# Edge phase rescheduled: the front of the edge MLP runs one block ahead, with rotating hT and s1 slots and a new order on four engines

A Trainium2 kernel in raw Bass, reviewed for correctness before it was run.

## The reference

~~~python
import numpy as np
import jax
import jax.numpy as jnp
def _softmax(x, axis=-1):
    return jax.nn.softmax(x, axis=axis)
def _gelu(x):
    return jax.nn.gelu(x, approximate=True)
def _silu(x):
    return jax.nn.silu(x)
def _sigmoid(x):
    return jax.nn.sigmoid(x)
def _layernorm(x, axis=-1, eps=1e-05):
    m = jnp.mean(x, axis=axis, keepdims=True)
    v = jnp.var(x, axis=axis, keepdims=True)
    return (x - m) / jnp.sqrt(v + eps)
def _scatter_add(tgt, idx, src, axis=0):
    return tgt.at[idx].add(src)
def _segment_sum(src, seg, n):
    return jax.ops.segment_sum(src, seg, n)
kernel_name = 'mk_gnn_preln_d1_gnn_r64_c80b62'
def setup_inputs(seed: int=0):
    np.random.seed(seed)
    _w = jnp.asarray
    def _rec_inputs():
        import jax
        import jax.numpy as jnp
        _gk = jax.random.key(seed)
        x = -0.0008691 + 1 * jax.random.normal(jax.random.fold_in(_gk, 1), (50000, 128), jnp.float32)
        src = jax.random.randint(jax.random.fold_in(_gk, 2), (12500,), 0, 50000, jnp.int32)
        dst = jax.random.randint(jax.random.fold_in(_gk, 3), (12500,), 0, 50000, jnp.int32)
        _o = jnp.argsort(dst, stable=True)
        src = src[_o]
        dst = dst[_o]
        edge_attr_3 = 0.000463381 + 0.999898 * jax.random.normal(jax.random.fold_in(_gk, 12), (12500, 3), jnp.float32)
        edge_attr_32 = jax.random.uniform(jax.random.fold_in(_gk, 13), (12500, 32), jnp.float32, 0.0, 1)
        edge_attr_5 = 0.000898722 + 1.00012 * jax.random.normal(jax.random.fold_in(_gk, 14), (12500, 5), jnp.float32)
        return (x, src, dst, edge_attr_3, edge_attr_32, edge_attr_5)
    x, src, dst, edge_attr_3, edge_attr_32, edge_attr_5 = _rec_inputs()
    def _L0_gnn_setup():
        import jax, jax.numpy as jnp
        import numpy as np
        N_ATOMS, N_PAIRS, F_DIM, N_RBF = (10000, 4000, 128, 32)
        N_MLPS = 5
        def _silu(x):
            return x * jax.nn.sigmoid(x)
        def _resmlp(x, w1, b1, w2, b2, wout):
            h = x + jnp.dot(_silu(jnp.dot(_silu(x), w1) + b1), w2) + b2
            return jnp.dot(_silu(h), wout)
        key = jax.random.key(seed)
        ks = jax.random.split(key, 16)
        f_scale = F_DIM ** (-0.5)
        r_scale = N_RBF ** (-0.5)
        return {'x': jax.random.normal(ks[0], (N_ATOMS, F_DIM), dtype=jnp.float32), 'rbf': jax.random.uniform(ks[1], (N_PAIRS, N_RBF), dtype=jnp.float32), 'pij': jax.random.normal(ks[2], (N_PAIRS, 3), dtype=jnp.float32), 'dij': jax.random.normal(ks[3], (N_PAIRS, 5), dtype=jnp.float32), 'w_rs': jax.random.normal(ks[4], (N_RBF, F_DIM), dtype=jnp.float32) * r_scale, 'w_rp': jax.random.normal(ks[5], (N_RBF, F_DIM), dtype=jnp.float32) * r_scale, 'w_rd': jax.random.normal(ks[6], (N_RBF, F_DIM), dtype=jnp.float32) * r_scale, 'w_pp': jax.random.normal(ks[7], (F_DIM, 2 * F_DIM), dtype=jnp.float32) * f_scale, 'w_pd': jax.random.normal(ks[8], (F_DIM, 2 * F_DIM), dtype=jnp.float32) * f_scale, 'res_w1': jax.random.normal(ks[9], (N_MLPS, F_DIM, F_DIM), dtype=jnp.float32) * f_scale, 'res_b1': jnp.zeros((N_MLPS, F_DIM), dtype=jnp.float32), 'res_w2': jax.random.normal(ks[10], (N_MLPS, F_DIM, F_DIM), dtype=jnp.float32) * f_scale, 'res_b2': jnp.zeros((N_MLPS, F_DIM), dtype=jnp.float32), 'res_wout': jax.random.normal(ks[11], (N_MLPS, F_DIM, F_DIM), dtype=jnp.float32) * f_scale, 'idx_i': jnp.sort(jax.random.randint(ks[12], (N_PAIRS,), 0, N_ATOMS, dtype=jnp.int32)), 'idx_j': jax.random.randint(ks[13], (N_PAIRS,), 0, N_ATOMS, dtype=jnp.int32)}
    _L0_gnn_all = _L0_gnn_setup()
    _L0_gnn_in = {k: v for k, v in _L0_gnn_all.items() if k in ('w_rs', 'w_rp', 'w_rd', 'w_pp', 'w_pd', 'res_w1', 'res_b1', 'res_w2', 'res_b2', 'res_wout')}
    del _L0_gnn_all
    return {'x': x, 'src': src, 'dst': dst, 'edge_attr_3': edge_attr_3, 'edge_attr_32': edge_attr_32, 'edge_attr_5': edge_attr_5, 'L0_gnn_w_rs': _L0_gnn_in['w_rs'], 'L0_gnn_w_rp': _L0_gnn_in['w_rp'], 'L0_gnn_w_rd': _L0_gnn_in['w_rd'], 'L0_gnn_w_pp': _L0_gnn_in['w_pp'], 'L0_gnn_w_pd': _L0_gnn_in['w_pd'], 'L0_gnn_res_w1': _L0_gnn_in['res_w1'], 'L0_gnn_res_b1': _L0_gnn_in['res_b1'], 'L0_gnn_res_w2': _L0_gnn_in['res_w2'], 'L0_gnn_res_b2': _L0_gnn_in['res_b2'], 'L0_gnn_res_wout': _L0_gnn_in['res_wout']}
def reference(x, src, dst, edge_attr_3, edge_attr_32, edge_attr_5, L0_gnn_w_rs, L0_gnn_w_rp, L0_gnn_w_rd, L0_gnn_w_pp, L0_gnn_w_pd, L0_gnn_res_w1, L0_gnn_res_b1, L0_gnn_res_w2, L0_gnn_res_b2, L0_gnn_res_wout):
    import jax
    import jax.numpy as jnp
    def _L0_gnn_ref(x, rbf, pij, dij, w_rs, w_rp, w_rd, w_pp, w_pd, res_w1, res_b1, res_w2, res_b2, res_wout, idx_i, idx_j):
        import jax, jax.numpy as jnp
        import numpy as np
        N_ATOMS, N_PAIRS, F_DIM, N_RBF = (10000, 4000, 128, 32)
        N_MLPS = 5
        def _silu(x):
            return x * jax.nn.sigmoid(x)
        def _resmlp(x, w1, b1, w2, b2, wout):
            h = x + jnp.dot(_silu(jnp.dot(_silu(x), w1) + b1), w2) + b2
            return jnp.dot(_silu(h), wout)
        n = x.shape[0]
        gs = jnp.dot(rbf, w_rs)
        gp = jnp.dot(rbf, w_rp)[:, None, :] * pij[:, :, None]
        gd = jnp.dot(rbf, w_rd)[:, None, :] * dij[:, :, None]
        xx = _resmlp(x, res_w1[0], res_b1[0], res_w2[0], res_b2[0], res_wout[0])
        xs = _resmlp(x, res_w1[1], res_b1[1], res_w2[1], res_b2[1], res_wout[1])[idx_j]
        xp = _resmlp(x, res_w1[2], res_b1[2], res_w2[2], res_b2[2], res_wout[2])[idx_j]
        xd = _resmlp(x, res_w1[3], res_b1[3], res_w2[3], res_b2[3], res_wout[3])[idx_j]
        s = xx + jax.ops.segment_sum(gs * xs, idx_i, num_segments=n)
        p = jax.ops.segment_sum(gp * xp[:, None, :], idx_i, num_segments=n)
        d = jax.ops.segment_sum(gd * xd[:, None, :], idx_i, num_segments=n)
        pa, pb = jnp.split(jnp.dot(p, w_pp), 2, axis=-1)
        da, db = jnp.split(jnp.dot(d, w_pd), 2, axis=-1)
        y = s + (pa * pb).sum(-2) + (da * db).sum(-2)
        return _resmlp(y, res_w1[4], res_b1[4], res_w2[4], res_b2[4], res_wout[4])
    h = jnp.maximum(_layernorm(x, axis=-1), 0.0)
    x = x + _L0_gnn_ref(h, edge_attr_32, edge_attr_3, edge_attr_5, L0_gnn_w_rs, L0_gnn_w_rp, L0_gnn_w_rd, L0_gnn_w_pp, L0_gnn_w_pd, L0_gnn_res_w1, L0_gnn_res_b1, L0_gnn_res_w2, L0_gnn_res_b2, L0_gnn_res_wout, src, dst)
    return x
_drawn_inputs = setup_inputs
def setup_inputs(seed=0):
    import zlib
    import numpy as np
    out = dict(_drawn_inputs(seed))
    spreads = {'L0_gnn_res_b1': (0.0, 0.1), 'L0_gnn_res_b2': (0.0, 0.1)}
    factors = {}
    for name, (base, spread) in spreads.items():
        noise = np.random.default_rng([zlib.crc32(name.encode()), seed]).standard_normal(out[name].shape)
        drawn = base * np.exp(spread * noise) if base else spread * noise
        out[name] = jnp.asarray(drawn.astype(out[name].dtype))
    for name, factor in factors.items():
        out[name] = (out[name] * factor).astype(out[name].dtype)
    return out
~~~

## The kernel before

This version passed the check below.

Parts that the change does not touch are left out, as marked.

~~~python
import concourse.bass as bass
from concourse import mybir
from contextlib import ExitStack
class Step:
    def __init__(self, i, c, unroll, total):
        if isinstance(i, int):
            i, c = 0, i * unroll + c
        self.i, self.c, self.unroll, self.total = i, c, unroll, total
        self.peeled = isinstance(i, int)
        self.part = self.done = self.place = None
    def live(self, lag=0):
        return not self.peeled or 0 <= self.c - lag < self.total
    def has(self, lag):
        return not self.peeled or self.c - lag >= 0
    def n(self, lag=0):
        return self.i * self.unroll + (self.c - lag)
    def slot(self, lag=0):
        return (self.c - lag) % self.unroll
    def uses(self, lag=0):
        return self.i + (self.c - lag) // self.unroll + 1
def alone(eng, passed):
    eng.sem_inc(passed, 1)
# ... lines 23 to 45 left out
def gnn_kernel(nc, x, src, dst, attr3, attr32, attr5, w_rs, w_rp, w_rd, w_pp, w_pd,
               w1, b1, w2, b2, wout, out):
    fp32, i32, bf16 = mybir.dt.float32, mybir.dt.int32, mybir.dt.bfloat16
    ALU = mybir.AluOpType
    ACT = mybir.ActivationFunctionType
    AX = mybir.AxisListType
    P = 128
    N, F = x.shape
    E = src.shape[0]
    NRBF, NP3, ND5, NMLP = attr32.shape[1], attr3.shape[1], attr5.shape[1], w1.shape[0]
    EPS = 1e-5
    TB = 4
    BLOCK = TB * P
    NB = -(-N // BLOCK)
    PICKS = (3, 2, 3, 2)
    PER = sum(PICKS)
    SORT_ITERATIONS = -(-E // (P * PER))
    T = SORT_ITERATIONS * PER
    SORT_PARTS = [1, SORT_ITERATIONS - 1, 1, SORT_ITERATIONS]
    BURST = PER
    FULL_P = E // T
    assert T <= 256
    REST = E - FULL_P * T
    V = 5
    R = P - V
    G = -(-(-(-E // R)) // TB)
    ROWS = G * TB * R
    C_P, C_ONE, C_RBF_A, C_D = 0, V, 2 * V, 32
    C_RBF_B = C_D + V
    NRBF_A = C_D - C_RBF_A
    KT = C_RBF_B + NRBF - NRBF_A
    W = 2 + KT
    SRC_ROWS = max(ROWS + 2, P * T + 1)
    PAD = N
    LOW = 256
    xb_view = lambda row, dram: dram[row, :].rearrange("(p t) f -> p t f", t=TB)
    ctx = ExitStack()
    with ctx:
        def sb(name, shape, dt=fp32):
            return ctx.enter_context(nc.sbuf_tensor(name, shape, dt))
        def sem(name):
            return ctx.enter_context(nc.semaphore(name))
        by_low = nc.dram_tensor("edges_by_low", [P * T, W], fp32, kind="Internal").ap()
        by_src = nc.dram_tensor("edges_by_src", [SRC_ROWS, W], fp32, kind="Internal").ap()
        ysum = nc.dram_tensor("node_sums", [N + P, F], fp32, kind="Internal").ap()
# ... lines 91 to 110 left out
        psum = [ctx.enter_context(nc.psum_tensor(f"bank{i}", [P, 512], fp32)) for i in range(8)]
# ... lines 112 to 125 left out
        def psb(name, shape, dt=fp32):
            return own.enter_context(nc.sbuf_tensor(name, shape, dt))
        def psem(name):
            return own.enter_context(nc.semaphore(name))
# ... lines 130 to 398 left out
        def node_phase(final, sort=None):
            m = NMLP - 1 if final else 0
            name = "f_" if final else "n_"
            LAG = 4
            AHEAD = 4
            with ExitStack() as own:
                def psem(nm):
                    return own.enter_context(nc.semaphore(name + nm))
# ... lines 407 to 415 left out
                with nc.Block() as block:
# ... lines 417 to 475 left out
                    def _(dve):
# ... lines 477 to 499 left out
                        def body(k):
# ... lines 501 to 530 left out
                            elif k.live(3):
# ... lines 532 to 536 left out
                                nc.vector.tensor_tensor(rowout[:, q, :, :].rearrange("p t f -> p (t f)"), psum[3][:, :],
                                                        xin[:, q, :, :].rearrange("p t f -> p (t f)"), ALU.add).then_inc(row_done, 1)
                        beside = sort.vector if sort else None
                        steps(dve, body, beside)
                    @block.scalar
                    def _(act):
                        def relu(k):
                            if k.live():
                                s = k.slot()
                                act.wait_ge(xT_done, k.n(-1))
                                if k.has(4):
                                    act.wait_ge(h2_done, k.n(3))
                                nc.scalar.activation(hT[:, s, :], psum[0][:, :], ACT.Relu).then_inc(hT_done, 1)
                        def silu1(k):
                            if k.live():
                                s = k.slot()
                                act.wait_ge(hT_done, k.n(-1))
                                if k.has(4):
                                    act.wait_ge(a_done, k.n(3))
                                nc.scalar.activation(s1[:, s, :], hT[:, s, :], ACT.Silu).then_inc(s1_done, 1)
                        def silu2(k):
                            if k.live(1):
                                s = k.slot(1)
                                act.wait_ge(a_done, k.n(0))
                                if k.has(5):
                                    act.wait_ge(b_done, k.n(4))
                                nc.scalar.activation(s2[:, s, :], psum[1][:, :], ACT.Silu, bias=b1_sb[:, m:m + 1]).then_inc(s2_done, 1)
                        def silu3(k, lag):
                            if k.live(lag):
                                s = k.slot(lag)
                                act.wait_ge(h2_done, k.n(lag - 1))
                                if k.has(lag + 4):
                                    act.wait_ge(o_done, k.n(lag + 3))
                                nc.scalar.activation(s3[:, s, :], h2[:, s, :], ACT.Silu).then_inc(s3_done, 1)
                        def rows_out(k):
                            if k.live(LAG):
                                s = k.slot(LAG)
                                act.wait_ge(o_done, k.n(LAG - 1))
                                if k.has(LAG + 4):
                                    act.wait_ge(stored[s], k.uses(LAG + 4) * 16)
                                nc.scalar.copy(rowout[:, s, :, :].rearrange("p t f -> p (t f)"), psum[3][:, :]).then_inc(row_done, 1)
                        def body(k):
                            if final:
# ... lines 580 to 596 left out
                    def _(pe):
                        def body(k):
                            if k.live():
                                s = k.slot()
                                if final:
                                    pe.wait_ge(y_in[s], k.uses() * 16)
                                else:
                                    pe.wait_ge(norm_done, k.n(-1))
                                if k.has(1):
                                    pe.wait_ge(hT_done, k.n(0))
                                for j in range(TB):
                                    last = nc.tensor.transpose(psum[0][:, j * P:(j + 1) * P], (yin if final else xn)[:, s, j, :], ident[:, :])
                                last.then_inc(xT_done, 1)
                            if sort:
                                beside(k, 0)
                            if k.live(1):
                                s = k.slot(1)
                                pe.wait_ge(s1_done, k.n(0))
                                if k.has(2):
                                    pe.wait_ge(s2_done, k.n(1))
                                nc.tensor.matmul(psum[1][:, :], w1_sb[:, m, :], s1[:, s, :], start=True, stop=True).then_inc(a_done, 1)
                            if sort:
                                beside(k, 1)
                            if k.live(2):
                                s = k.slot(2)
                                pe.wait_ge(s2_done, k.n(1))
                                if k.has(3):
                                    pe.wait_ge(h2_done, k.n(2))
                                nc.tensor.matmul(psum[2][:, :], w2_sb[:, m, :], s2[:, s, :], start=True, stop=True).then_inc(b_done, 1)
                            if k.live(3):
                                s = k.slot(3)
# ... lines 628 to 642 left out
def edge_phase(nc, env):
    fp32, i32 = mybir.dt.float32, mybir.dt.int32
    ALU = mybir.AluOpType
    ACT = mybir.ActivationFunctionType
    P, F, TB, V, R, G, KT, W, BLOCK, EPS = (env[n] for n in ("P", "F", "TB", "V", "R", "G", "KT", "W", "BLOCK", "EPS"))
# ... lines 648 to 654 left out
    MLP = (2, 3, 1)
    C_ONE, C_P, C_D, C_RBF_B = (env[n] for n in ("C_ONE", "C_P", "C_D", "C_RBF_B"))
    U = 3
# ... lines 658 to 668 left out
    AB = sb("AB", [P, 2, 4, F])
# ... lines 670 to 674 left out
    HT_AT_G, BANK_A, BANK_B, BANK_O, BANK_AB, BANK_SEG, BANK_C, BANK_TU = psum
    SRC_T, GRAM, S_CARRY = BANK_SEG[:, 0:P], BANK_SEG[:, P:3 * P], BANK_SEG[0:V, 3 * P:4 * P]
    BANK_T, BANK_U = BANK_TU[:, 0:2 * F], BANK_TU[:, 3 * F:4 * F]
    def tiles(dram_rows):
        return dram_rows.rearrange("(t r) w -> r t w", r=R)
    with ExitStack() as own:
        def sem(nm):
            return own.enter_context(nc.semaphore("e_" + nm))
# ... lines 683 to 696 left out
        def steps(eng, body):
            run_steps(eng, body, U, G, U + 1, 2, 1)
        def nm(k, lag, m, plus=0):
            return k.n(lag) * 3 + (m + plus)
        def nt(k, j, plus=0):
            return k.n(1) * TB + (j + plus)
        def first_tile(k, j, back):
            return k.peeled and (k.c - 1) * TB + j - back < 0
        def previous(k, j):
            return k.live(1 if j else 2)
        with nc.Block() as block:
            @block.sync
            def _(sp):
                sp.wait_ge(nxt_clear, 1)
                def load(k, lag):
# ... lines 712 to 714 left out
                    if k.has(lag + U):
# ... lines 716 to 718 left out
                        alone(sp, passed)
                        sp.wait_ge(x_in[s], k.uses(lag + U) * 64)
                        alone(sp, passed)
                    start = k.n(lag) * (TB * R)
                    sp.dma_start(er[V:P, s, :, :], tiles(by_src[bass.ds(start + 1, TB * R), :])).then_inc(rows_in[s], 16)
                    sp.dma_start(er[0:V, s, :, :], tiles(by_src[bass.ds(start, TB * R), :])[0].partition_broadcast(V)).then_inc(rows_in[s], 16)
                    with nc.allow_non_contiguous_dma(reason="one word of each row"):
                        sp.dma_start(nxt[V:P, s, :], tiles(by_src[bass.ds(start + 2, TB * R), 0:1])[:, :, 0].bitcast(i32),
                                     allow_slow_non_contiguous=True).then_inc(rows_in[s], 16)
                def body(k):
                    if k.peeled and k.c == 0:
# ... lines 730 to 733 left out
            def _(pool):
                nc.gpsimd.memset(nxt[:, :, :], 0).then_inc(nxt_clear, 1)
                def carry_rows(k, lag):
                    if not k.live(lag):
                        return
                    s = k.slot(lag)
                    pool.wait_ge(rows_in[s], k.uses(lag) * 48)
                    alone(pool, passed)
                    nc.gpsimd.tensor_copy(er[0:V, s, :, 2:2 + C_RBF_B], unit[:, :, :]).then_inc(unit_done, 1)
                def gather(k, lag, tiles):
                    if not k.live(lag):
                        return
                    s = k.slot(lag)
                    if k.has(lag + U) and tiles[0] == 0:
                        pool.wait_ge(norm_done, k.n(lag + U - 1))
                        alone(pool, passed)
                    for j in tiles:
                        nc.gpsimd.indirect_dma_start(
                            out=xg[:, s, j, :], out_offset=None, in_=x,
                            in_offset=bass.IndirectOffsetOnAxis(ap=er[:, s, j, 1:2].bitcast(i32), axis=0)).then_inc(x_in[s], 16)
                def scale(k, lag):
                    if k.live(lag):
                        s = k.slot(lag)
                        pool.wait_ge(mv_done, k.n(lag - 1))
                        alone(pool, passed)
                        nc.gpsimd.tensor_scalar(ve[:, s, :], mv[:, s, :, 1], EPS, None, ALU.add).then_inc(ve_done, 1)
                        pool.wait_ge(ve_done, k.n(lag - 1))
                        nc.gpsimd.tensor_tensor(rstd[:, s, :], ve[:, s, :], neghalf[:, :], ALU.pow).then_inc(rstd_done, 1)
                def add_row(k, j):
                    if previous(k, j):
                        b, s = (j - 1) % TB, k.slot(1 if j else 2)
                        pool.wait_ge(u_done, nt(k, j))
                        if not first_tile(k, j, 2):
                            pool.wait_ge(added[(j - 2) % TB], (k.n(0) if j > 1 else k.n(1)) * 16)
                        alone(pool, passed)
                        nc.gpsimd.indirect_dma_start(
                            out=ysum, out_offset=bass.IndirectOffsetOnAxis(ap=row_i[:, s, b:b + 1], axis=0),
                            in_=urow[:, b, 0, :], in_offset=None, compute_op=ALU.add).then_inc(added[b], 16)
                def body(k):
                    if k.peeled and k.c == 0:
                        carry_rows(k, 0)
                        gather(k, 0, range(TB))
                        scale(k, 0)
                    for j in range(TB):
                        add_row(k, j)
                        if k.live(1):
                            s = k.slot(1)
                            pool.wait_ge(prod_done, nt(k, j, 1))
                            if not first_tile(k, j, 2):
                                pool.wait_ge(u_ps, nt(k, j, -1))
                            nc.gpsimd.tensor_tensor(allsum[:, j % 2, 0, :], prod[:, j % 2, 0, :], prod[:, j % 2, 1, :], ALU.add).then_inc(sum1_done, 1)
                            pool.wait_ge(sum1_done, nt(k, j, 1))
                            pool.wait_ge(ms_done, nt(k, j, 1))
                            nc.gpsimd.tensor_tensor(allsum[:, j % 2, 1, :], allsum[:, j % 2, 0, :], msg[:, s, j, :], ALU.add).then_inc(sum_done, 1)
                        if j == 0:
                            carry_rows(k, -1)
                        if j < 2:
                            gather(k, -1, (2 * j, 2 * j + 1))
                        if j == 2:
                            scale(k, -1)
                steps(pool, body)
                for j in range(TB):
                    pool.wait_ge(added[j], 16 * G)
            @block.vector
            def _(dve):
                def indices(k, lag):
                    if not k.live(lag):
                        return
                    s = k.slot(lag)
                    n = k.n(lag - 1)
                    dve.wait_ge(rows_in[s], k.uses(lag) * 48)
                    if k.has(lag + U):
                        dve.wait_ge(seg_ps, k.n(lag + U - 1) * TB)
                        dve.wait_ge(added[TB - 1], k.n(lag + U - 1) * 16)
                    nc.vector.tensor_copy(srcf[:, s, :], er[:, s, :, 0].bitcast(i32))
# ... lines 809 to 814 left out
                    dve.wait_ge(idx_b, n)
                    nc.vector.tensor_scalar(row_i[:, s, :], nxtf[:, s, :], trash[:, 0:1], None, ALU.add).then_inc(row_done, 1)
                def stats_of(k, lag):
                    if k.live(lag):
                        s = k.slot(lag)
                        dve.wait_ge(x_in[s], k.uses(lag) * 64)
                        for j in range(TB):
                            last = nc.vector.bn_stats(stats[:, s, j, :], xg[:, s, j, :])
# ... lines 823 to 828 left out
                def normalise(k, lag):
                    if k.live(lag):
                        s = k.slot(lag)
                        dve.wait_ge(rstd_done, k.n(lag - 1))
                        if k.has(lag + U):
                            dve.wait_ge(xT_done, k.n(lag + U - 1))
                        for j in range(TB):
                            last = nc.vector.tensor_scalar(xn[:, s, j, :], xg[:, s, j, :], mv[:, s, j, 0:1],
                                                           rstd[:, s, j:j + 1], ALU.subtract, ALU.mult)
                        last.then_inc(norm_done, 1)
                def residual(k, m):
                    if k.live():
                        dve.wait_ge(b_done, nm(k, 0, m, 1))
                        if k.has(1):
                            dve.wait_ge(s3_done, nm(k, 1, m, 1))
                        nc.vector.scalar_tensor_tensor(out=h2[:, m, :], in0=BANK_B[:, :], scalar=b2_sb[:, MLP[m]:MLP[m] + 1],
                                                       in1=hT[:, 0, :], op0=ALU.add, op1=ALU.add).then_inc(h2_done, 1)
                def message(k, m):
                    if k.live():
                        s = k.slot()
                        dve.wait_ge(o_done, nm(k, 0, m, 1))
                        dve.wait_ge(gate_done, nm(k, 0, m, 1))
                        if k.has(U):
                            dve.wait_ge(ab_ps if m < 2 else sum_done, k.n(U - 1) * TB)
                            if m == 2:
                                dve.wait_ge(c_done, k.n(U - 1) * TB)
                        dest = mT[:, s, m, :] if m < 2 else msg[:, s, :, :].rearrange("p t f -> p (t f)")
                        nc.vector.tensor_tensor(dest, BANK_O[:, :], gate[:, m, :], ALU.mult).then_inc(msg_done, 1)
                def seg_masks(k, j):
                    if k.live(1):
                        s, q = k.slot(1), j % 2
                        dve.wait_ge(seg_ps, nt(k, j, 1))
                        if not first_tile(k, j, 2):
                            dve.wait_ge(u_ps, nt(k, j, -1))
                            dve.wait_ge(t_done, nt(k, j, -1))
                            dve.wait_ge(c_done, nt(k, j, -1))
                        nc.vector.tensor_scalar(same[:, q, :], SRC_T, srcf[:, s, j:j + 1], None, ALU.is_equal).then_inc(same_done, 1)
                        dve.wait_ge(same_done, nt(k, j, 1))
                        nc.vector.tensor_tensor(gram[:, q, :, :], GRAM.rearrange("p (a b) -> p a b", a=2),
                                                same[:, q, :].unsqueeze(1).to_broadcast([P, 2, P]), ALU.mult).then_inc(gram_done, 1)
                        nc.vector.tensor_scalar(last_w[:, q, :], er[:, s, j, 2:2 + C_RBF_B], same[:, q, P - 1:P], None, ALU.mult).then_inc(lastw_done, 1)
                def seg_carry(k, j):
                    if k.live(1):
                        s = k.slot(1)
                        dve.wait_ge(msg_done, k.n(0) * 3)
                        if first_tile(k, j, 1):
                            nc.vector.tensor_copy(msg[0:V, s, j, :], zeros[0:V, 0:F]).then_inc(ms_done, 1)
                        else:
                            dve.wait_ge(c_done, nt(k, j, 0))
                            nc.vector.tensor_copy(msg[0:V, s, j, :], S_CARRY).then_inc(ms_done, 1)
                def seg_prod(k, j):
                    if k.live(1):
                        q = j % 2
                        dve.wait_ge(t_done, nt(k, j, 1))
                        dve.wait_ge(ab_carried, nt(k, j, 1))
                        if not first_tile(k, j, 2):
                            dve.wait_ge(sum1_done, nt(k, j, -1))
                        nc.vector.tensor_tensor(prod[:, q, :, :], BANK_T.rearrange("p (a b) -> p a b", a=2),
                                                AB[:, q, :, :].rearrange("p (a b) f -> p a b f", b=2)[:, :, 0, :], ALU.mult).then_inc(prod_done, 1)
                def body(k):
                    if k.peeled and k.c == 0:
                        indices(k, 0)
                        stats_of(k, 0)
                        normalise(k, 0)
                    seg_carry(k, 0)
                    if k.live():
                        dve.wait_ge(xT_done, k.n(-1))
                        if k.has(1):
                            dve.wait_ge(s1_done, k.n(0))
                        nc.vector.tensor_scalar_max(hT[:, 0, :], HT_AT_G[:, :], 0.0).then_inc(hT_done, 1)
                    seg_masks(k, 0)
                    indices(k, -1)
                    seg_prod(k, 0)
                    seg_carry(k, 1)
                    seg_masks(k, 1)
                    residual(k, 0)
                    seg_carry(k, 2)
                    seg_prod(k, 1)
                    residual(k, 1)
                    message(k, 0)
                    seg_masks(k, 2)
                    stats_of(k, -1)
                    residual(k, 2)
                    seg_carry(k, 3)
                    seg_prod(k, 2)
                    message(k, 1)
                    normalise(k, -1)
                    seg_masks(k, 3)
                    message(k, 2)
                    seg_prod(k, 3)
                steps(dve, body)
            @block.scalar
            def _(act):
                def silu1(k):
                    if k.live():
                        act.wait_ge(hT_done, k.n(-1))
                        if k.has(1):
                            act.wait_ge(a_done, nm(k, 1, 2, 1))
                        nc.scalar.activation(s1[:, 0, :], hT[:, 0, :], ACT.Silu).then_inc(s1_done, 1)
                def silu2(k, m):
                    if k.live():
                        act.wait_ge(a_done, nm(k, 0, m, 1))
                        if k.has(1):
                            act.wait_ge(b_done, nm(k, 1, m, 1))
                        nc.scalar.activation(s2[:, m, :], BANK_A[:, :], ACT.Silu, bias=b1_sb[:, MLP[m]:MLP[m] + 1]).then_inc(s2_done, 1)
                def silu3(k, m):
                    if k.live():
                        act.wait_ge(h2_done, nm(k, 0, m, 1))
                        if k.has(1):
                            act.wait_ge(o_done, nm(k, 1, m, 1))
                        nc.scalar.activation(s3[:, m, :], h2[:, m, :], ACT.Silu).then_inc(s3_done, 1)
                def edges_T(k):
                    if k.live():
                        act.wait_ge(eT_ps, k.n(-1))
                        if k.has(U):
                            act.wait_ge(seg_ps, k.n(U - 1) * TB)
                        nc.scalar.copy(eT[:, k.slot(), :], HT_AT_G[0:KT, :]).then_inc(eT_done, 1)
                def gates(k, m):
                    if k.live():
                        act.wait_ge(g_ps, nm(k, 0, m, 1))
                        if k.has(1):
                            act.wait_ge(msg_done, nm(k, 1, m, 1))
                        nc.scalar.copy(gate[:, m, :], HT_AT_G[:, :]).then_inc(gate_done, 1)
                def halves(k, j):
                    if k.live(1):
                        q = j % 2
                        act.wait_ge(ab_ps, nt(k, j, 1))
                        if not first_tile(k, j, 2):
                            act.wait_ge(c_done, nt(k, j, -1))
                            act.wait_ge(t_done, nt(k, j, -1))
                            act.wait_ge(prod_done, nt(k, j, -1))
                        flat = AB[:, q, :, :].rearrange("p a f -> p (a f)")
                        nc.scalar.copy(flat, BANK_AB[:, :]).then_inc(ab_done, 1)
                        act.wait_ge(ab_done, nt(k, j, 1))
                        if first_tile(k, j, 1):
                            nc.scalar.copy(flat[0:V, :], zeros[0:V, :]).then_inc(ab_carried, 1)
                        else:
                            act.wait_ge(c_done, nt(k, j, 0))
                            nc.scalar.copy(flat[0:V, :], BANK_C[0:V, :]).then_inc(ab_carried, 1)
                def sums_out(k, j):
                    if previous(k, j):
                        b = (j - 1) % TB
                        act.wait_ge(u_ps, nt(k, j))
                        if not first_tile(k, j, TB + 1):
                            act.wait_ge(added[b], (k.n(1) if j else k.n(2)) * 16)
                        nc.scalar.copy(urow[:, b, 0, :], BANK_U).then_inc(u_done, 1)
                def body(k):
                    halves(k, 0)
                    silu1(k)
                    sums_out(k, 0)
                    edges_T(k)
                    silu2(k, 0)
                    gates(k, 0)
                    silu2(k, 1)
                    halves(k, 1)
                    silu3(k, 0)
                    sums_out(k, 1)
                    silu2(k, 2)
                    gates(k, 1)
                    silu3(k, 1)
                    halves(k, 2)
                    sums_out(k, 2)
                    silu3(k, 2)
                    gates(k, 2)
                    halves(k, 3)
                    sums_out(k, 3)
                steps(act, body)
            @block.tensor
            def _(pe):
                def rows_T(k):
                    if k.live():
                        pe.wait_ge(norm_done, k.n(-1))
                        if k.has(1):
                            pe.wait_ge(gate_done, nm(k, 1, 2, 1))
                        for j in range(TB):
                            last = nc.tensor.transpose(HT_AT_G[:, j * P:(j + 1) * P], xn[:, k.slot(), j, :], ident[:, :])
                        last.then_inc(xT_done, 1)
                def edges_T(k):
                    if k.live():
                        pe.wait_ge(unit_done, k.n(-1))
                        pe.wait_ge(rows_in[k.slot()], k.uses() * 48)
                        pe.wait_ge(hT_done, k.n(-1))
                        alone(pe, passed)
                        for j in range(TB):
                            last = nc.tensor.transpose(HT_AT_G[0:KT, j * P:(j + 1) * P], er[:, k.slot(), j, 2:W], ident[:, :])
                        last.then_inc(eT_ps, 1)
                def up(k, m):
                    if k.live():
                        pe.wait_ge(s1_done, k.n(-1))
                        if m or k.has(1):
                            pe.wait_ge(s2_done, nm(k, 0, m, 0))
                        nc.tensor.matmul(BANK_A[:, :], w1_sb[:, MLP[m], :], s1[:, 0, :], start=True, stop=True).then_inc(a_done, 1)
                def down(k, m):
                    if k.live():
                        pe.wait_ge(s2_done, nm(k, 0, m, 1))
                        if m or k.has(1):
                            pe.wait_ge(h2_done, nm(k, 0, m, 0))
                        nc.tensor.matmul(BANK_B[:, :], w2_sb[:, MLP[m], :], s2[:, m, :], start=True, stop=True).then_inc(b_done, 1)
                def gates(k, m):
                    if k.live():
                        pe.wait_ge(eT_done, k.n(-1))
                        if m:
                            pe.wait_ge(gate_done, nm(k, 0, m, 0))
                        if m < 2:
                            last = nc.tensor.matmul(HT_AT_G[:, :], wr_sb[:, m, :], eT[:, k.slot(), :], start=True, stop=True)
# ... lines 1034 to 1036 left out
                        last.then_inc(g_ps, 1)
                def outp(k, m):
                    if k.live():
                        pe.wait_ge(s3_done, nm(k, 0, m, 1))
                        if m or k.has(1):
                            pe.wait_ge(msg_done, nm(k, 0, m, 0))
                        if m < 2:
                            last = nc.tensor.matmul(BANK_O[:, :], wo_sb[:, MLP[m], :], s3[:, m, :], start=True, stop=True)
# ... lines 1045 to 1047 left out
                        last.then_inc(o_done, 1)
                def seg(k, j):
                    if k.live(1):
                        s, cols = k.slot(1), slice(j * P, (j + 1) * P)
                        pe.wait_ge(row_done, k.n(0))
                        if not first_tile(k, j, 1):
                            pe.wait_ge(gram_done, nt(k, j))
                        pe.wait_ge(ms_done, nt(k, j, 1))
                        nc.tensor.matmul(GRAM[:, 0:P], eT[C_P:C_P + V, s, cols], eT[C_P:C_P + V, s, cols], start=True, stop=True).then_inc(gram3_ps, 1)
                        nc.tensor.transpose(SRC_T, srcf[:, s, j:j + 1].to_broadcast([P, P]), ident[:, :])
                        pe.wait_ge(gram3_ps, nt(k, j, 1))
                        nc.tensor.matmul(GRAM[:, P:2 * P], eT[C_D:C_D + V, s, cols], eT[C_D:C_D + V, s, cols], start=True, stop=True).then_inc(seg_ps, 1)
                def halves(k, j):
                    if k.live(1):
                        s, cols = k.slot(1), slice(j * P, (j + 1) * P)
                        pe.wait_ge(msg_done, nm(k, 1, 1, 1))
                        if not first_tile(k, j, 1):
                            pe.wait_ge(ab_done, nt(k, j, 0))
                        nc.tensor.matmul(BANK_AB[:, 0:2 * F], mT[:, s, 0, cols], wpp_sb[:, :], start=True, stop=True)
                        nc.tensor.matmul(BANK_AB[:, 2 * F:4 * F], mT[:, s, 1, cols], wpd_sb[:, :], start=True, stop=True).then_inc(ab_ps, 1)
                def carry(k, j):
                    if k.live(1):
                        s, q = k.slot(1), j % 2
                        pe.wait_ge(lastw_done, nt(k, j, 1))
                        pe.wait_ge(ab_carried, nt(k, j, 1))
                        pe.wait_ge(ms_done, nt(k, j, 1))
                        flat = AB[:, q, :, :].rearrange("p a f -> p (a f)")
                        nc.tensor.matmul(BANK_C[0:V, 0:2 * F], last_w[:, q, C_P:C_P + V], flat[:, 0:2 * F], start=True, stop=True)
                        nc.tensor.matmul(BANK_C[0:V, 2 * F:4 * F], last_w[:, q, C_D:C_D + V], flat[:, 2 * F:4 * F], start=True, stop=True)
                        nc.tensor.matmul(S_CARRY, last_w[:, q, C_ONE:C_ONE + V], msg[:, s, j, :], start=True, stop=True).then_inc(c_done, 1)
                def inner(k, j):
                    if k.live(1):
                        q = j % 2
                        pe.wait_ge(gram_done, nt(k, j, 1))
                        if not first_tile(k, j, 1):
                            pe.wait_ge(u_done, nt(k, j))
                        nc.tensor.matmul(BANK_T[:, 0:F], gram[:, q, 0, :], AB[:, q, 1, :], start=True, stop=True)
                        nc.tensor.matmul(BANK_T[:, F:2 * F], gram[:, q, 1, :], AB[:, q, 3, :], start=True, stop=True).then_inc(t_done, 1)
                def sums(k, j):
                    if previous(k, j):
                        q = (j - 1) % 2
                        pe.wait_ge(sum_done, nt(k, j))
                        nc.tensor.matmul(BANK_U, same[:, q, :], allsum[:, q, 1, :], start=True, stop=True).then_inc(u_ps, 1)
                def body(k):
                    rows_T(k)
                    seg(k, 0)
                    halves(k, 0)
                    sums(k, 0)
                    edges_T(k)
                    up(k, 0)
                    carry(k, 0)
                    inner(k, 0)
                    gates(k, 0)
                    up(k, 1)
                    seg(k, 1)
                    halves(k, 1)
                    down(k, 0)
                    sums(k, 1)
                    up(k, 2)
                    carry(k, 1)
                    inner(k, 1)
                    gates(k, 1)
                    down(k, 1)
                    outp(k, 0)
                    seg(k, 2)
                    halves(k, 2)
                    sums(k, 2)
                    down(k, 2)
                    carry(k, 2)
                    inner(k, 2)
                    outp(k, 1)
                    gates(k, 2)
                    seg(k, 3)
                    halves(k, 3)
                    sums(k, 3)
                    outp(k, 2)
                    carry(k, 3)
                    inner(k, 3)
                steps(pe, body)
_PRE = "L0_gnn_"
_INS = ["x", "src", "dst", "edge_attr_3", "edge_attr_32", "edge_attr_5"] + [
    _PRE + n for n in ("w_rs", "w_rp", "w_rd", "w_pp", "w_pd", "res_w1", "res_b1", "res_w2", "res_b2", "res_wout")]
def kernel(**inputs):
    import numpy as _np
    import concourse.bacc as _bacc
    from concourse import mybir as _mybir
    from concourse.bass_utils import run_bass_kernel_spmd as _run
    nc = _bacc.Bacc("TRN2", target_bir_lowering=False, num_devices=1)
    arrays, args = {}, []
    for name in _INS:
        a = _np.ascontiguousarray(inputs[name])
        arrays[f"in_{name}_dram"] = a
        args.append(nc.dram_tensor(f"in_{name}_dram", a.shape, _mybir.dt.from_np(a.dtype), kind="ExternalInput").ap())
    out = nc.dram_tensor("out_0_dram", inputs["x"].shape, _mybir.dt.float32, kind="ExternalOutput").ap()
# ... lines 1142 to 1145 left out
~~~

## The change

The edge phase should lose less time at the start of each step. Transposing the normalised rows, the ReLU, the first SiLU and the edge-feature transpose for block k+1 therefore run at the end of step k, and a prologue at step 0 handles block 0. `hT` and `s1` rotate over `k.slot()` so that a block's residual and up-projections can still read them while the next block's are written. Pool issues its carry rows and gathers earlier, and the VectorE, ScalarE and TensorE bodies are interleaved anew around the four-tile segment chain.

~~~diff
--- before.py
+++ after.py
@@ -768,30 +768,35 @@
                         alone(pool, passed)
                         nc.gpsimd.indirect_dma_start(
                             out=ysum, out_offset=bass.IndirectOffsetOnAxis(ap=row_i[:, s, b:b + 1], axis=0),
                             in_=urow[:, b, 0, :], in_offset=None, compute_op=ALU.add).then_inc(added[b], 16)
+                def all_sums(k, j):
+                    if k.live(1):
+                        s = k.slot(1)
+                        pool.wait_ge(prod_done, nt(k, j, 1))
+                        if not first_tile(k, j, 2):
+                            pool.wait_ge(u_ps, nt(k, j, -1))
+                        nc.gpsimd.tensor_tensor(allsum[:, j % 2, 0, :], prod[:, j % 2, 0, :], prod[:, j % 2, 1, :], ALU.add).then_inc(sum1_done, 1)
+                        pool.wait_ge(sum1_done, nt(k, j, 1))
+                        pool.wait_ge(ms_done, nt(k, j, 1))
+                        nc.gpsimd.tensor_tensor(allsum[:, j % 2, 1, :], allsum[:, j % 2, 0, :], msg[:, s, j, :], ALU.add).then_inc(sum_done, 1)
                 def body(k):
                     if k.peeled and k.c == 0:
                         carry_rows(k, 0)
                         gather(k, 0, range(TB))
                         scale(k, 0)
-                    for j in range(TB):
-                        add_row(k, j)
-                        if k.live(1):
-                            s = k.slot(1)
-                            pool.wait_ge(prod_done, nt(k, j, 1))
-                            if not first_tile(k, j, 2):
-                                pool.wait_ge(u_ps, nt(k, j, -1))
-                            nc.gpsimd.tensor_tensor(allsum[:, j % 2, 0, :], prod[:, j % 2, 0, :], prod[:, j % 2, 1, :], ALU.add).then_inc(sum1_done, 1)
-                            pool.wait_ge(sum1_done, nt(k, j, 1))
-                            pool.wait_ge(ms_done, nt(k, j, 1))
-                            nc.gpsimd.tensor_tensor(allsum[:, j % 2, 1, :], allsum[:, j % 2, 0, :], msg[:, s, j, :], ALU.add).then_inc(sum_done, 1)
-                        if j == 0:
-                            carry_rows(k, -1)
-                        if j < 2:
-                            gather(k, -1, (2 * j, 2 * j + 1))
-                        if j == 2:
-                            scale(k, -1)
+                    carry_rows(k, -1)
+                    gather(k, -1, (0, 1))
+                    add_row(k, 0)
+                    all_sums(k, 0)
+                    gather(k, -1, (2, 3))
+                    add_row(k, 1)
+                    all_sums(k, 1)
+                    scale(k, -1)
+                    add_row(k, 2)
+                    all_sums(k, 2)
+                    add_row(k, 3)
+                    all_sums(k, 3)
                 steps(pool, body)
                 for j in range(TB):
                     pool.wait_ge(added[j], 16 * G)
             @block.vector
@@ -841,9 +846,9 @@
                         dve.wait_ge(b_done, nm(k, 0, m, 1))
                         if k.has(1):
                             dve.wait_ge(s3_done, nm(k, 1, m, 1))
                         nc.vector.scalar_tensor_tensor(out=h2[:, m, :], in0=BANK_B[:, :], scalar=b2_sb[:, MLP[m]:MLP[m] + 1],
-                                                       in1=hT[:, 0, :], op0=ALU.add, op1=ALU.add).then_inc(h2_done, 1)
+                                                       in1=hT[:, k.slot(), :], op0=ALU.add, op1=ALU.add).then_inc(h2_done, 1)
                 def message(k, m):
                     if k.live():
                         s = k.slot()
                         dve.wait_ge(o_done, nm(k, 0, m, 1))
@@ -884,48 +889,51 @@
                         if not first_tile(k, j, 2):
                             dve.wait_ge(sum1_done, nt(k, j, -1))
                         nc.vector.tensor_tensor(prod[:, q, :, :], BANK_T.rearrange("p (a b) -> p a b", a=2),
                                                 AB[:, q, :, :].rearrange("p (a b) f -> p a b f", b=2)[:, :, 0, :], ALU.mult).then_inc(prod_done, 1)
+                def rectify(k, lag):
+                    if k.live(lag):
+                        dve.wait_ge(xT_done, k.n(lag - 1))
+                        if k.has(lag + U):
+                            dve.wait_ge(s1_done, k.n(lag + U - 1))
+                        nc.vector.tensor_scalar_max(hT[:, k.slot(lag), :], HT_AT_G[:, :], 0.0).then_inc(hT_done, 1)
                 def body(k):
                     if k.peeled and k.c == 0:
                         indices(k, 0)
                         stats_of(k, 0)
                         normalise(k, 0)
+                        rectify(k, 0)
                     seg_carry(k, 0)
-                    if k.live():
-                        dve.wait_ge(xT_done, k.n(-1))
-                        if k.has(1):
-                            dve.wait_ge(s1_done, k.n(0))
-                        nc.vector.tensor_scalar_max(hT[:, 0, :], HT_AT_G[:, :], 0.0).then_inc(hT_done, 1)
                     seg_masks(k, 0)
+                    seg_carry(k, 1)
+                    seg_prod(k, 0)
                     indices(k, -1)
-                    seg_prod(k, 0)
-                    seg_carry(k, 1)
                     seg_masks(k, 1)
                     residual(k, 0)
                     seg_carry(k, 2)
                     seg_prod(k, 1)
+                    stats_of(k, -1)
+                    seg_masks(k, 2)
                     residual(k, 1)
                     message(k, 0)
-                    seg_masks(k, 2)
-                    stats_of(k, -1)
-                    residual(k, 2)
                     seg_carry(k, 3)
                     seg_prod(k, 2)
-                    message(k, 1)
                     normalise(k, -1)
                     seg_masks(k, 3)
+                    residual(k, 2)
+                    message(k, 1)
+                    rectify(k, -1)
+                    seg_prod(k, 3)
                     message(k, 2)
-                    seg_prod(k, 3)
                 steps(dve, body)
             @block.scalar
             def _(act):
-                def silu1(k):
-                    if k.live():
-                        act.wait_ge(hT_done, k.n(-1))
-                        if k.has(1):
-                            act.wait_ge(a_done, nm(k, 1, 2, 1))
-                        nc.scalar.activation(s1[:, 0, :], hT[:, 0, :], ACT.Silu).then_inc(s1_done, 1)
+                def silu1(k, lag):
+                    if k.live(lag):
+                        act.wait_ge(hT_done, k.n(lag - 1))
+                        if k.has(lag + U):
+                            act.wait_ge(a_done, nm(k, lag + U, 2, 1))
+                        nc.scalar.activation(s1[:, k.slot(lag), :], hT[:, k.slot(lag), :], ACT.Silu).then_inc(s1_done, 1)
                 def silu2(k, m):
                     if k.live():
                         act.wait_ge(a_done, nm(k, 0, m, 1))
                         if k.has(1):
@@ -936,14 +944,14 @@
                         act.wait_ge(h2_done, nm(k, 0, m, 1))
                         if k.has(1):
                             act.wait_ge(o_done, nm(k, 1, m, 1))
                         nc.scalar.activation(s3[:, m, :], h2[:, m, :], ACT.Silu).then_inc(s3_done, 1)
-                def edges_T(k):
-                    if k.live():
-                        act.wait_ge(eT_ps, k.n(-1))
-                        if k.has(U):
-                            act.wait_ge(seg_ps, k.n(U - 1) * TB)
-                        nc.scalar.copy(eT[:, k.slot(), :], HT_AT_G[0:KT, :]).then_inc(eT_done, 1)
+                def edges_T(k, lag):
+                    if k.live(lag):
+                        act.wait_ge(eT_ps, k.n(lag - 1))
+                        if k.has(lag + U):
+                            act.wait_ge(seg_ps, k.n(lag + U - 1) * TB)
+                        nc.scalar.copy(eT[:, k.slot(lag), :], HT_AT_G[0:KT, :]).then_inc(eT_done, 1)
                 def gates(k, m):
                     if k.live():
                         act.wait_ge(g_ps, nm(k, 0, m, 1))
                         if k.has(1):
@@ -972,53 +980,57 @@
                         if not first_tile(k, j, TB + 1):
                             act.wait_ge(added[b], (k.n(1) if j else k.n(2)) * 16)
                         nc.scalar.copy(urow[:, b, 0, :], BANK_U).then_inc(u_done, 1)
                 def body(k):
+                    if k.peeled and k.c == 0:
+                        silu1(k, 0)
+                        edges_T(k, 0)
+                    silu2(k, 0)
                     halves(k, 0)
-                    silu1(k)
                     sums_out(k, 0)
-                    edges_T(k)
-                    silu2(k, 0)
                     gates(k, 0)
                     silu2(k, 1)
                     halves(k, 1)
+                    sums_out(k, 1)
                     silu3(k, 0)
-                    sums_out(k, 1)
+                    gates(k, 1)
                     silu2(k, 2)
-                    gates(k, 1)
-                    silu3(k, 1)
                     halves(k, 2)
                     sums_out(k, 2)
-                    silu3(k, 2)
+                    silu3(k, 1)
                     gates(k, 2)
                     halves(k, 3)
                     sums_out(k, 3)
+                    silu3(k, 2)
+                    silu1(k, -1)
+                    edges_T(k, -1)
                 steps(act, body)
             @block.tensor
             def _(pe):
-                def rows_T(k):
-                    if k.live():
-                        pe.wait_ge(norm_done, k.n(-1))
-                        if k.has(1):
-                            pe.wait_ge(gate_done, nm(k, 1, 2, 1))
+                def rows_T(k, lag):
+                    if k.live(lag):
+                        pe.wait_ge(norm_done, k.n(lag - 1))
+                        if k.has(lag + 1):
+                            pe.wait_ge(gate_done, nm(k, lag + 1, 2, 1))
                         for j in range(TB):
-                            last = nc.tensor.transpose(HT_AT_G[:, j * P:(j + 1) * P], xn[:, k.slot(), j, :], ident[:, :])
+                            last = nc.tensor.transpose(HT_AT_G[:, j * P:(j + 1) * P], xn[:, k.slot(lag), j, :], ident[:, :])
                         last.then_inc(xT_done, 1)
-                def edges_T(k):
-                    if k.live():
-                        pe.wait_ge(unit_done, k.n(-1))
-                        pe.wait_ge(rows_in[k.slot()], k.uses() * 48)
-                        pe.wait_ge(hT_done, k.n(-1))
+                def edges_T(k, lag):
+                    if k.live(lag):
+                        s = k.slot(lag)
+                        pe.wait_ge(unit_done, k.n(lag - 1))
+                        pe.wait_ge(rows_in[s], k.uses(lag) * 48)
+                        pe.wait_ge(hT_done, k.n(lag - 1))
                         alone(pe, passed)
                         for j in range(TB):
-                            last = nc.tensor.transpose(HT_AT_G[0:KT, j * P:(j + 1) * P], er[:, k.slot(), j, 2:W], ident[:, :])
+                            last = nc.tensor.transpose(HT_AT_G[0:KT, j * P:(j + 1) * P], er[:, s, j, 2:W], ident[:, :])
                         last.then_inc(eT_ps, 1)
                 def up(k, m):
                     if k.live():
                         pe.wait_ge(s1_done, k.n(-1))
                         if m or k.has(1):
                             pe.wait_ge(s2_done, nm(k, 0, m, 0))
-                        nc.tensor.matmul(BANK_A[:, :], w1_sb[:, MLP[m], :], s1[:, 0, :], start=True, stop=True).then_inc(a_done, 1)
+                        nc.tensor.matmul(BANK_A[:, :], w1_sb[:, MLP[m], :], s1[:, k.slot(), :], start=True, stop=True).then_inc(a_done, 1)
                 def down(k, m):
                     if k.live():
                         pe.wait_ge(s2_done, nm(k, 0, m, 1))
                         if m or k.has(1):
@@ -1088,42 +1100,45 @@
                         q = (j - 1) % 2
                         pe.wait_ge(sum_done, nt(k, j))
                         nc.tensor.matmul(BANK_U, same[:, q, :], allsum[:, q, 1, :], start=True, stop=True).then_inc(u_ps, 1)
                 def body(k):
-                    rows_T(k)
+                    if k.peeled and k.c == 0:
+                        rows_T(k, 0)
+                        edges_T(k, 0)
+                    up(k, 0)
                     seg(k, 0)
                     halves(k, 0)
                     sums(k, 0)
-                    edges_T(k)
-                    up(k, 0)
+                    gates(k, 0)
                     carry(k, 0)
                     inner(k, 0)
-                    gates(k, 0)
                     up(k, 1)
                     seg(k, 1)
                     halves(k, 1)
                     down(k, 0)
                     sums(k, 1)
-                    up(k, 2)
                     carry(k, 1)
                     inner(k, 1)
                     gates(k, 1)
+                    up(k, 2)
+                    seg(k, 2)
+                    halves(k, 2)
                     down(k, 1)
                     outp(k, 0)
-                    seg(k, 2)
-                    halves(k, 2)
                     sums(k, 2)
-                    down(k, 2)
                     carry(k, 2)
                     inner(k, 2)
-                    outp(k, 1)
                     gates(k, 2)
                     seg(k, 3)
                     halves(k, 3)
+                    down(k, 2)
+                    outp(k, 1)
+                    rows_T(k, -1)
                     sums(k, 3)
-                    outp(k, 2)
                     carry(k, 3)
                     inner(k, 3)
+                    outp(k, 2)
+                    edges_T(k, -1)
                 steps(pe, body)
 _PRE = "L0_gnn_"
 _INS = ["x", "src", "dst", "edge_attr_3", "edge_attr_32", "edge_attr_5"] + [
     _PRE + n for n in ("w_rs", "w_rp", "w_rd", "w_pp", "w_pd", "res_w1", "res_b1", "res_w2", "res_b2", "res_wout")]
~~~

## The check

The check is the build for the chip, then a run in the instruction-level simulator with its race detector on. The run must end, and the outputs must be finite and agree with the reference within bounds. The ways it can end:

A. it passes
B. a data race: two accesses to the same memory (SBUF, PSUM or DRAM) that nothing orders, a PSUM bank conflict among them
C. a semaphore race: a wait that different increments can meet, or an increment or clear that is not ordered with a wait and can change what the wait sees
D. deadlock or hang: instructions wait on each other for ever, whether the build finds the cycle, the simulator stops, or the run times out
E. NaN or inf turns up in an output or on the way
F. wrong values: finite, but they differ from the reference by more than the check allows
G. a read of memory that was never written or still holds another tile's data, or an access out of bounds
H. the build refuses the kernel: no space, an operand or instruction that the hardware rules do not allow, or a check of the builder such as low-precision accumulation
I. the chip stops the program with an error

## The review, before the run

Notation: step k handles the MLP of block k, the segment tiles of block k-1 and prefetch of block k+1. U = 3, TB = 4, G = 26.

**hT slots.**
- `rectify(k, -1)` writes slot (k+1)%3, last used by block k-2. It waits `s1_done >= n(1)` = k-1, so block k-2's SiLU has read it.
- The other reader, `residual`, is on the same engine. Block k-2's `message(…, 2)` had already waited on `o_done`, which depends on that residual's `h2_done`.
- At c = 2 the first reuse is block 3 in slot 0, waiting for 1: correct.

**s1 slots.**
- `silu1(k, -1)` waits `a_done >= nm(k, 2, 2, 1)` = 3(k-2)+3, so all three `up` matmuls of block k-2 are done.
- `up(k, m)` waits `s1_done >= k+1` and reads `k.slot()`, the slot the previous step wrote.
- Allocations are not shown. The node phase reuses these buffers at distance 4 (`k.has(4)`), which fits four shared slots.

**HT_AT_G (bank 0).**
- It has three kinds of writer and readers on two engines.
- `rows_T(k, -1)` waits `gate_done >= 3k+3`, then `rectify` waits `xT_done >= k+2`.
- PE `edges_T` waits `hT_done >= k+2`, the ACT copy waits `eT_ps >= k+2`, and next step's `gates(…, 0)` waits `eT_done`. The chain is closed, so no two engines meet in the bank.

**Other shared banks.** The Trainium skill's PSUM page makes bank and quadrant the unit of collision, not the address.
- BANK_TU: `sums` waits `sum_done`, so `seg_prod` has finished reading T. `inner` waits `u_done`, so ACT has finished reading U. PE still issues sums then inner for every j.
- BANK_SEG: `carry` waits `lastw_done`; `seg(k, j+1)` waits `gram_done` and `ms_done`, hence the S_CARRY read.
- BANK_AB, BANK_C, A, B and O keep their old waits, and their m and j orders are unchanged.

**eT.** ACT `edges_T(k, -1)` waits `seg_ps >= 4(k-1)`, the end of block k-2's segment reads. Safe.

**xn, xg, mv, rstd.** The block-based waits are unchanged and still exact.

**Deadlock, the riskiest area.** Tracing the in-order queues:
- DVE `seg_carry(k, 1)` now precedes `seg_prod(k, 0)`. It needs `carry(k, 0)`, which needs masks 0, ACT `halves(k, 0)` and `gates(k, 0)`. The latter waits on `eT_done` from the previous step.
- `indices(k, -1)` needs `added[3] >= 16(k-1)`, from Pool `add_row(k, 0)`, now behind `carry_rows` and two gathers. Those need block k+1's load and `norm_done >= k-1`, both independent of step k's segment work.
- `stats_of(k, -1)` needs gathers 2 and 3, which sit behind `all_sums(k, 0)`. That needs `seg_prod(k, 0)`, earlier on DVE.
- `normalise(k, -1)` needs `scale`, behind `all_sums(k, 1)`; `seg_prod(k, 1)` precedes both.
- `rows_T(k, -1)` needs `normalise` and ACT `gates(k, 2)`. The latter sits behind `silu3(k, 1)` and `residual(k, 1)`, which needs PE `down(k, 1)`, earlier.
- `sums(k, 3)` needs `all_sums(k, 2)`; `inner(k, 3)` needs `sums_out(k, 3)`; `outp(k, 2)` needs `silu3(k, 2)` and `message(k, 1)`. All point backwards.
- Of this step's work, ACT's closing `silu1` and `edges_T` wait only for `rectify` and PE `edges_T`. No cycle.

**Ends.**
- At step 0 every engine has a matching block-0 prologue, each producer ahead of its consumers; `has(1)`, `has(2)` and `has(3)` suppress the first waits.
- At k = 25 `live(-1)` is false for all five parts. Steps 26 and 27 run only segment work. The final `added[j]` count stays 16·26.

**DMA semaphores.** Each `x_in` slot still gets 64 per block. Two adds on one `added[b]` never overlap, because `sums_out` waits for the earlier one.

**er reuse.** Moving `carry_rows` up relies on the load's hidden waits covering `last_w`, but the load overwrites the same rows, so it needed them already.

**Numerics.** Operands and arithmetic are unchanged.

The least trusted place is the unseen allocation of `hT` and `s1`: too few slots, or a buffer aliased onto slots 1 and 2.

A 86%, B 5%, C 1%, D 3%, E 0.5%, F 2%, G 1%, H 1%, I 0.5%.

Forecast: A

## The result

The version passed the check.

## Which parts matter

Each of these was run through the same check:

- the change without its part at lines 772 to 845 (from `def body(k):`) of the kernel before: failed with a data race ("RaceCondition: Single-core race (core 0) / WRITE(hT) without proper synchronization with prior op READ(hT) which is DVE instruction #2038, but this WRITE is only synchronized with DVE instructions through #2035. / Prior Instruction I-5475 : DVE TensorScalarPtr wait:S[e_s3_done]>=6 out=[dt.float32@h2_set+1024:[[2048, 128], [1, 512]]] in=[dt.float32@bank2_set:[[512, 128], [1, 512]], dt.float32@b2_sb_set+1:[[5, 128], [1, 1]], dt.float32@hT_set:[[2048, 128], [1, 512]]] op0=AluOpType.add reverse0=False op1=AluOpType.add reverse1=False apply_transpose=False is")

## Why

It holds because every buffer that now sees block k+1 arrive during step k either has a slot of its own or already had a closed chain of waits.

**hT, where a run decides.** `rectify(k, -1)` writes the slot of block k+1, while `residual(k, m)` now reads `hT[:, k.slot(), :]`. The part left out in the run covers the new Pool body and this one index, so `residual` went back to `hT[:, 0, :]`.

The message prints the residual's wait as `e_s3_done` >=6. From `nm(k, 1, m, 1)`, with m = 2 given by `h2_set+1024`, that is 3(k-1)+3 = 6, so k = 2. In that step `rectify` writes block 3, which is slot 0. At steps 0 and 1 it writes slots 1 and 2, so step 2 is the first clash.

In the new DVE body only `message(k, 1)` stands between `residual(k, 2)` and `rectify(k, -1)`. It waits for `o_done` of m = 1, which does not cover the m = 2 residual. The waits of `rectify` on `xT_done` and `s1_done` do not cover it either. Sharing an engine was not accepted as order: the write was "only synchronized with DVE instructions through #2035", and the read is #2038.

In the full change the step-2 residuals read slot 2. The last residual on slot 0 belonged to block 0. Its `h2_done` feeds `silu3`, then `outp`, whose `o_done` the block-0 `message(k, 2)` waited for. The SiLU reader is covered by `dve.wait_ge(s1_done, k.n(lag + U - 1))`, here k-1.

The message also shows a row of 2048 elements for `hT`, four slots of 512, so three rotating slots fit. By reading, the left-out version would also have used block 0's rows as block 1's residual. That run failed with the race, and no wrong values are shown.

**Bank 0.** `rows_T(k, -1)` waits `gate_done` at 3k+3, the last evacuation of block k's gates. Then `xT_done`, `hT_done`, `eT_ps` and `eT_done` pass the bank along the chain. Waiting for `nm(k, lag + 1, 1, 1)` instead would have let the transposes overwrite gate 2 while ScalarE read it (not run).

**s1.** `up` and `silu1` both moved to slot indexing. Left on slot 0, an `up` for a block in slot 1 or 2 would disagree with its producer and read another block's activation (not run).

**Queue order.** In Pool's queue `gather(k, -1, (2, 3))` stands after `all_sums(k, 0)`. On DVE `seg_prod(k, 0)` stands before `stats_of(k, -1)`, so the sums can run before DVE waits for those gathers. `scale(k, -1)` stands after `all_sums(k, 1)`, and `seg_prod(k, 1)` precedes `normalise(k, -1)`. Putting `stats_of` ahead of `seg_prod(k, 0)` would make a cycle: DVE waits for `x_in`, while Pool stands before gather 2 waiting for `prod_done` (not run).

**What is not settled.** Two pieces left together, so the run does not show whether the new Pool order is needed. The race it reports concerns only `hT`. No run isolates the TensorE or ScalarE reorder. The load's waits on `er` are only partly printed; for the rest only the pass speaks.

## On a chip

No chip run is shown, so whether the earlier front end saves time there is open. The Trainium skill's PSUM page says that two engines in one bank and quadrant at the same time raise an error on hardware; the waits on bank 0 and the two-region banks are argued safe from the code and the simulator's pass, not measured.

## The review in hindsight

The forecast was right. The deciding step was under hT: the review named both readers and did not stop at "`residual`, is on the same engine". It went on to "Block k-2's `message(…, 2)` had already waited on `o_done`, which depends on that residual's `h2_done`." The left-out run shows that this second half matters, because the detector rejected a same-engine write after a read that nothing had waited for.

The review took slot 0's first reuse to be block 3 at c = 2, which is the step in which the reported race falls. It named the allocations of `hT` and `s1` as least trusted; the message's 2048-element row confirms the four-slot inference for `hT`.

One weakness is that it did not say what the new index in `residual` protects against. The new order puts `rectify(k, -1)` after `residual(k, 2)` with only `message(k, 1)` between them, so the slot index alone keeps the two apart.

## What to carry to other kernels

When a producer is moved one block ahead into a rotating slot, list every reader of its buffer, those on the producer's own engine included, and move all of them to the rotating slot. Here one reader left on slot 0 gave a reported race, though reader and writer were both VectorE instructions. For every reuse of a slot, the first included, find the wait that proves the old reader finished; program order on one engine did not count as one.
